# A change to a kernel

A Trainium2 kernel in raw Bass. Each change is traced through the code before it is run; then its result is given, and at the end why.

## The inputs

From the reference program:

~~~python
kernel_name = 'mk_macaron_d2_jaxref_r8_e0b0c8'
~~~

The reference program's inputs, by name, type and shape:

~~~text
L0_attn_x: float32 [4, 512, 128]
L0_attn_wq: float32 [128, 128]
L0_attn_wk: float32 [128, 128]
L0_attn_wv: float32 [128, 128]
L0_attn_out_w: float32 [128, 128]
L0_attn_out_b: float32 [128]
L0_ffn_q_node_w: float32 [15, 128]
L0_ffn_q_node_b: float32 [15]
L0_ffn_q_w1: float32 [16, 128, 64]
L0_ffn_q_b1: float32 [16, 64]
L0_ffn_q_w2: float32 [16, 64, 128]
L0_ffn_q_b2: float32 [16, 128]
L0_ffn_k_node_w: float32 [15, 128]
L0_ffn_k_node_b: float32 [15]
L0_ffn_k_w1: float32 [16, 128, 64]
L0_ffn_k_b1: float32 [16, 64]
L0_ffn_k_w2: float32 [16, 64, 128]
L0_ffn_k_b2: float32 [16, 128]
L0_ffn_v_node_w: float32 [15, 128]
L0_ffn_v_node_b: float32 [15]
L0_ffn_v_w1: float32 [16, 128, 64]
L0_ffn_v_b1: float32 [16, 64]
L0_ffn_v_w2: float32 [16, 64, 128]
L0_ffn_v_b2: float32 [16, 128]
L1_attn_norm_w: float32 [128]
L1_attn_W_in: float32 [128, 512]
L1_attn_conv_w: float32 [256, 4]
L1_attn_conv_b: float32 [256]
L1_attn_W_x: float32 [256, 96]
L1_attn_W_dt: float32 [64, 256]
L1_attn_b_dt: float32 [256]
L1_attn_A_log: float32 [256, 16]
L1_attn_D: float32 [256]
L1_attn_W_out: float32 [256, 128]
L1_ffn_gate_w: float32 [8, 128]
L1_ffn_gate_bias: float32 [8]
L1_ffn_w1: float32 [8, 256, 128]
L1_ffn_w2: float32 [8, 128, 256]
L1_ffn_w3: float32 [8, 256, 128]
L1_ffn_sw1: float32 [256, 128]
L1_ffn_sw2: float32 [128, 256]
L1_ffn_sw3: float32 [256, 128]
~~~

## The kernel

This version passes the check below. Parts that the changes do not touch are left out, as marked.

~~~python
from contextlib import ExitStack
import numpy as np
import concourse.bass as bass
from concourse import mybir
F32 = mybir.dt.float32
F32R = mybir.dt.float32r
BF16 = mybir.dt.bfloat16
ALU = mybir.AluOpType
ACT = mybir.ActivationFunctionType
AX_X = mybir.AxisListType.X
P = 128
T = 512
NT = T // P
BATCHES = 4
PAIRS = BATCHES // 2
LEAVES, LEAF_W, TREES = 16, 64, 3
M1 = LEAVES * LEAF_W // P
STEPS = TREES * M1
EXPERTS, MLPS = 8, 9
MSTEPS = MLPS * 2
MLP_ORDER = [EXPERTS] + list(range(EXPERTS))
HEADS, DH, SLOTS = 16, 8, 6
NSTATE, NHALF = 16, 2
C_RING, C_LOADS = 3, 8
EPS = 1e-5
LEAF_SCALE = float(np.float32(1.0) / np.sqrt(P).astype(np.float32))
HALF_ROOT = float(np.sqrt(np.float32(0.5)))
HEAD_SCALE = float(1.0 / np.sqrt(np.float32(DH)))
LAYERS = ["ffn", "mha", "ffn", "moe", "mamba", "moe"]
UNITS = [(kind, slot) for _ in range(PAIRS) for kind in LAYERS for slot in range(2)]
# ... lines 31 to 51 left out
    for step in range(2 * NS2):
# ... lines 53 to 113 left out
    def __init__(self, sem, kind, per, step=1):
        self.sem, self.kind, self.per, self.step = sem, kind, per, step
        self.made = 0
    def by(self, instruction):
        self.made += 1
        instruction.then_inc(self.sem, self.step)
    def at(self, k, i):
        assert 0 <= k * self.per + i < self.per * COUNT[self.kind]
        return (k * self.per + i + 1) * self.step
    def whole(self):
        assert self.made == self.per * COUNT[self.kind], (self.made, self.per, self.kind)
def program(nc, A, out):
    with ExitStack() as ctx:
        def sb(name, shape, dt=F32, stack=ctx):
            return stack.enter_context(nc.sbuf_tensor(name, shape, dt))
        def sem(name):
            return ctx.enter_context(nc.semaphore(name))
        bank = ctx.enter_context(nc.psum_tensor("bank", [P, 8, T], F32))
# ... lines 132 to 136 left out
        win = [sb(f"win_{s}", [P, 4, P], F32R) for s in "hl"]
# ... lines 138 to 147 left out
        wx = sb("wx", [P, NHALF, 96])
        wdt = sb("wdt", [64, NHALF, P])
        wout = sb("wout", [P, NHALF, P])
# ... lines 151 to 153 left out
        conv_w = col[:, 5:13].rearrange("p (m c) -> p m c", m=NHALF)
        conv_b, b_dt, d_skip = col[:, 13:15], col[:, 15:17], col[:, 17:19]
# ... lines 156 to 158 left out
        ident = sb("ident", [P, P])
# ... lines 160 to 244 left out
        def q_of(h):
            return a_qs[h // 8][:, h % 8 // 2, :]
        def k_of(h):
            return a_ks[h // 8][:, h % 8, :]
# ... lines 249 to 271 stand in the diff
        max_dram = nc.dram_tensor("max_dram", [QUADS, 12, T], BF16, kind="Internal").ap()
        signals = []
        def sig(name, kind, per, step=1):
            signals.append(Signal(sem(name), kind, per, step))
            return signals[-1]
# ... lines 277 to 296 left out
        t_sc = sig("t_sc", "ffn", 1)
        t_bit = sig("t_bit", "ffn", 1)
        t_cnt = sig("t_cnt", "ffn", TREES)
        t_sel = sig("t_sel", "ffn", TREES)
        e_log = sig("e_log", "moe", 1)
        e_sub = sig("e_sub", "moe", 1)
        e_exp = sig("e_exp", "moe", NT)
        e_prt = sig("e_prt", "moe", 1)
# ... lines 305 to 335 left out
        m_hs = sig("m_hs", "moe", MSTEPS)
        m_s2 = sig("m_s2", "moe", MSTEPS)
        m_y = sig("m_y", "moe", 1)
        m_ytr = sig("m_ytr", "moe", 1)
        m_res = sig("m_res", "moe", 1)
# ... lines 341 to 346 left out
        a_fill = sig("a_fill", "pair", 5)
# ... lines 348 to 353 left out
        a_rld = sig("a_rld", "pair", 1, 16)
# ... lines 355 to 365 left out
        a_otr = sig("a_otr", "mha", 4)
        a_norm = sig("a_norm", "mha", 4)
        a_ctr = sig("a_ctr", "mha", 1)
# ... lines 369 to 375 stand in the diff
        n_sil = sig("n_sil", "mamba", 4)
        n_xdb = sig("n_xdb", "mamba", 1)
        n_dtc = sig("n_dtc", "mamba", 1)
# ... lines 379 to 388 left out
        n_poss = sig("n_poss", "mamba", 2)
        n_b0 = sig("n_b0", "mamba", 1, 16)
        n_db0 = sig("n_db0", "mamba", 2)
        n_dts = sig("n_dts", "mamba", 2)
        n_dtxs = sig("n_dtxs", "mamba", 2)
        n_dxt = sig("n_dxt", "mamba", 1)
        n_sxs = sig("n_sxs", "mamba", NSTATE - 1)
        n_das = sig("n_das", "mamba", 2 * NSTATE)
        n_dbs = sig("n_dbs", "mamba", 2 * NSTATE - 2)
        n_scan = sig("n_scan", "mamba", 2 * NSTATE)
        n_hcs = sig("n_hcs", "mamba", 2 * NSTATE)
        n_ya = sig("n_ya", "mamba", 2 * NSTATE)
        n_y = sig("n_y", "mamba", 2)
        n_o = sig("n_o", "mamba", 1)
# ... lines 403 to 409 stand in the diff
            return UNITS[u - 1] == ("mha", 1)
        def ffn_lag(u):
            return FFN_LAG if UNITS[u][1] == 1 else 3 * after_heads(u)
        def norms(u):
            return 2 if UNITS[u][0] == "mamba" else 1
        def scaled_by_act(u):
            return u > 0 and UNITS[u - 1][0] == "mamba"
# ... lines 417 to 424 left out
        def batch_of(u):
            return 2 * (u // PER_PAIR) + UNITS[u][1]
        def smalls(eng):
            eng.wait_ge(small_in, 16 * NSMALL)
# ... lines 429 to 434 stand in the diff
            return (4, 5, 2, 3)[i % 4] if i < RING_OF_4 else 4 + i % 2
        def flat(ap):
            return ap.rearrange("p a b -> p (a b)")
# ... lines 438 to 440 left out
        def _(sp):
            def load(dst, src, signal):
                return sp.dma_start(dst, src).then_inc(signal, 16)
# ... lines 444 to 448 left out
            def head_rows(k, side):
                sp.wait_ge(a_prt.sem, a_prt.at(k, 3 * side + 2))
                if k % 2 == 1:
                    for n in range(2):
                        sp.wait_ge(a_ldq[n].sem, a_ldq[n].at(k - 1, 0))
                        sp.wait_ge(a_ldk[n].sem, a_ldk[n].at(k - 1, 1))
                for slot, n, part in PART_RUNS:
                    for odd in range(2):
# ... lines 457 to 459 left out
                        a_wr.by(sp.dma_start(dst.rearrange("(c d) h t -> (d h) c t", c=n), src))
            def half_queries(k, n):
                sp.wait_ge(a_wr.sem, a_wr.at(k, 5))
                pairs = slice(4 * n, 4 * n + 4)
                a_ldq[n].by(sp.dma_start(a_qs[n][:], stack_dram[0].rearrange("o r h t -> (o r) h t")[:, pairs]))
            def half_keys(k, n):
                sp.wait_ge(a_wr.sem, a_wr.at(k, 11))
                pairs = slice(4 * n, 4 * n + 4)
                for odd in range(2):
                    a_ldk[n].by(sp.dma_start(a_ks[n][64 * odd:64 * odd + 64, odd::2], stack_dram[1, odd][:, pairs]))
            def state_rows(k):
                sp.wait_ge(n_crs.sem, n_crs.at(k, 0))
                n_cwr.by(sp.dma_start(c_dram, n_crow[64:96]))
# ... lines 473 to 478 stand in the diff
                        sp.wait_ge(n_hcs.sem, n_hcs.at(k, 4 * (j - C_RING) + 3))
                    n_cld[j % C_RING].by(sp.dma_start(n_cs[:, j % C_RING],
                                                      c_dram[NSTATE + 2 * j:NSTATE + 2 * j + 2].unsqueeze(0).to_broadcast([P, 2, T])))
            def combine_rows(k, p):
                sp.wait_ge(e_row.sem, e_row.at(k, 0))
                m_cwr.by(sp.dma_start(comb_dram[p], comb[p]))
                sp.wait_ge(m_cwr.sem, m_cwr.at(k, 0))
                for n in range(EXPERTS // 2):
                    if n == 0 and UNITS[UNITS_OF_EXPERTS[k] - 1][0] == "mamba":
                        sp.wait_ge(n_hcs.sem, n_hcs.at(kth[UNITS_OF_EXPERTS[k] - 1], 2 * NSTATE - 1))
                    if p == 0 and n == 3:
                        sp.wait_ge(unit_done, done_before(UNITS_OF_EXPERTS[k]))
                    m_cld[n].by(sp.dma_start(m_c[p][n],
                                             comb_dram[p, 2 * n:2 * n + 2].unsqueeze(0).to_broadcast([P, 2, T])))
            batch(0)
            for dst, name in ((col, "col"), (ident, "ident"), (tree, "tree")):
# ... lines 495 to 497 left out
            load(stage_b[:], A["bias"], bias_in)
# ... lines 499 to 504 left out
            small = [(t[:], name) for t, name in ((owT, "owT"), (wx, "wx"), (wdt, "wdt"), (wout, "wout"),
# ... lines 506 to 515 left out
            for n, what in enumerate(SPLITS):
                if n >= 2:
                    sp.wait_ge(w_lo.sem, w_lo.at(0, n - 2))
                src = A[what] if isinstance(what, str) else A["mw"][:, what * MW1:(what + 1) * MW1]
                w_in[n % 2].by(sp.dma_start(split_src(n), src))
            for u, (kind, p) in enumerate(UNITS):
                k = kth[u]
                if kind == "mha":
                    if p == 0:
                        sp.wait_ge(unit_done, done_before(u))
                        half_queries(k, 1)
                        half_keys(k, 1)
                    for quad in range(QUADS):
                        if p == 0 and quad == 3:
                            sp.wait_ge(a_s2.sem, a_s2.at(k, NS2 // 2 - 1))
                            half_queries(k + 1, 0)
                            half_keys(k + 1, 0)
                        sp.wait_ge(a_mok.sem, a_mok.at(k, quad))
                        if p == 1:
                            sp.wait_ge(a_mld[quad].sem, a_mld[quad].at(k - 1, 1))
                        a_mwr.by(sp.dma_start(max_dram[quad], a_mT))
                        sp.wait_ge(a_mwr.sem, a_mwr.at(k, quad))
# ... lines 538 to 543 left out
                        if p == 1 and quad == 0:
                            sp.wait_ge(a_s2.sem, a_s2.at(k - 1, NS2 - 1))
                            half_queries(k, 1)
                            half_keys(k, 1)
                if kind == "ffn" and u + 1 < NU and UNITS[u + 1][0] == "mha":
# ... lines 549 to 551 left out
                    if k == 0:
                        sp.wait_ge(rows_in, 64)
                        sp.wait_ge(w_lo.sem, w_lo.at(0, len(SPLITS) - 1))
# ... lines 555 to 561 left out
                if kind == "moe" and u % PER_PAIR >= PER_PAIR - 2:
                    if p == 1:
                        for n in range(2):
                            sp.wait_ge(m_res.sem, m_res.at(k - 1 + n, 0))
                            b = batch_of(u - 1 + n)
                            load(out[b].rearrange("t p d -> p t d"), X[:, b], x_out)
            sp.wait_ge(x_out, 16 * BATCHES)
        @block.gpsimd
        def _(pool):
# ... lines 571 to 594 left out
            def hand_over(u, i):
                if u + 1 < NU:
                    prologue(u + 1, stage_at(POOL_STAGES, i, UNITS[u + 1][0], UNITS[u][0]))
            def blank(pair, n):
                for odd in range(2):
                    other = a_ks[n][64 * (1 - odd):64 * (1 - odd) + 64, odd::2]
                    a_fill.by(nc.gpsimd.memset(other.bitcast(F32), 0.0))
                    pool.wait_ge(a_fill.sem, a_fill.at(pair, 2 * n + odd))
# ... lines 603 to 610 left out
            for u, (kind, p) in enumerate(UNITS):
                k = kth[u]
                if kind == "ffn":
                    prologue(u + 1, "guess")
                    if u + 1 < NU and UNITS[u + 1][0] == "mha":
# ... lines 616 to 618 left out
                        blank(kth[u + 1] // 2, 0)
                if kind == "moe":
                    for i in range(MSTEPS):
                        hand_over(u, i - MOE_LAG * p)
                if kind == "mha":
# ... lines 624 to 629 left out
                        if p == 1:
                            pool.wait_ge(a_pv.sem, a_pv.at(k - 1, (11, 15)[n]))
                        a_vok.by(nc.gpsimd.tensor_copy(
                            a_v[:, :, heads, 0:DH], a_vs[:].rearrange("p t (h d) -> p t h d", d=DH)[:, :, heads]))
# ... lines 634 to 642 stand in the diff
                        if i % 4 == 0:
                            pool.wait_ge(n_cld[j % C_RING].sem, n_cld[j % C_RING].at(k, j // C_RING))
                        if i >= 4:
                            pool.wait_ge(n_ya.sem, n_ya.at(k, i - 4))
                        n_hcs.by(nc.gpsimd.tensor_tensor(n_hc[:, i % 4, :], n_h[:, i % 4, :],
                                                         n_cs[:, j % C_RING, i // 2 % 2, :], ALU.mult))
                        if i % 2 == 1:
                            hand_over(u, i // 2)
                unit_end(pool, u)
        @block.scalar
        def _(act):
            def bias_part(first, src):
                b_hi.by(act.activation(parts_b[first:P], src[first:P], ACT.Copy))
            def tree_split(t, which):
                act.wait_ge(fw_in[2 * t + which], 16)
                fw_hi.by(act.activation(fw_part(t, which, 0), stage_fw[:, t, which, :], ACT.Copy))
# ... lines 659 to 664 left out
            r_hi.by(act.activation(rw[0][:], stage_rw, ACT.Copy))
# ... lines 666 to 670 left out
            def prologue(u, stage):
                if u == NU:
                    return
                kind, p = UNITS[u]
                k = kth[u]
                if stage == "norm":
                    act.wait_ge(g_off.sem, g_off.at(kth[u - 1], 0))
                    for t in range(NT):
                        ins = act.activation(xm[p][:, t, :] if kind == "mamba" else xn[:, p, t, :], X[:, batch_of(u), t, :],
                                             ACT.Identity, bias=shift[:, t:t + 1],
                                             scale=rstd[:, norms(u) - 1, t:t + 1])
                    g_xn.by(ins)
                if stage == "high":
                    act.wait_ge(g_tr.sem, g_tr.at(u, 0))
                    g_xh.by(act.activation(xT[0][:, p, :], bank[:, 7, :], ACT.Copy,
                                           scale=norm_w if kind == "mamba" else 1.0))
# ... lines 687 to 699 left out
            def ffn(u, k):
# ... lines 701 to 743 left out
            def probs(k, qt):
# ... lines 745 to 747 left out
                f_prob.by(act.activation(f_p[:, qt % 2, :], bank[:, 5, :], ACT.Exp, bias=f_s[:, 1, qt:qt + 1],
                                         scale=LEAF_SCALE, accum_out=f_s[:, 2, qt:qt + 1]))
# ... lines 750 to 753 left out
            def moe(u, k):
                p = UNITS[u][1]
                for i in range(MSTEPS + 1):
                    if i < MSTEPS:
# ... lines 758 to 760 left out
                        elif i >= 2:
                            act.wait_ge(m_hs.sem, m_hs.at(k, i - 2))
                        m_silu.by(act.activation(m_sl[:, i % 2, :], bank[:, i % 2, :], ACT.Silu))
                    hand_over(u, i - MOE_LAG * p)
                act.wait_ge(m_s2.sem, m_s2.at(k, MSTEPS - 1))
                m_y.by(act.activation(m_yT[:], bank[:, 6, :], ACT.Copy))
            def mha(u, k):
# ... lines 768 to 772 left out
                for s_ in range(NS2):
# ... lines 774 to 784 left out
                    if s_ >= HEAD_LAG[p] + 5 and s_ >= 1:
                        hand_over(u, s_ - HEAD_LAG[p])
                if p == 1:
                    heads_out(k - 1, 2 * QUADS - 1)
            def head_job(k, job, n):
                b = job_bank(HEADS_JOBS.index((job, k % 2, n)))
                if job == "turn":
# ... lines 792 to 794 left out
                    a_mok.by(act.activation(a_mT, bank[0:12, b, 0:T // 2].bitcast(BF16), ACT.Copy))
                if job == "vals":
# ... lines 797 to 799 left out
                    a_vst.by(act.activation(flat(a_vs[:]), bank[:, b, :], ACT.Copy))
                if job == "ctr":
                    act.wait_ge(a_ctr.sem, a_ctr.at(k, 0))
                    a_cok.by(act.activation(a_o[:], bank[:, b, :], ACT.Copy))
            def heads_out(k, quad):
                act.wait_ge(a_pv.sem, a_pv.at(k, NT * quad + NT - 1))
                if quad == QUADS:
                    act.wait_ge(a_out.sem, a_out.at(k, 0))
                elif quad >= 1:
# ... lines 809 to 827 stand in the diff
                for m in range(2):
                    act.wait_ge(n_dtp.sem, n_dtp.at(k, m))
                    n_abss.by(act.activation(n_abs[:, m, :], bank[:, m, :], ACT.Abs, bias=b_dt[:, m:m + 1]))
                act.wait_ge(n_abss.sem, n_abss.at(k, 1))
                n_us.by(act.activation(n_u, n_abs, ACT.Exp, scale=-1.0))
                act.wait_ge(n_us.sem, n_us.at(k, 0))
                for m in range(2):
                    n_lns.by(act.activation(n_ln[:, m], n_u[:, m], ACT.Ln, bias=1.0))
                    n_sqs.by(act.activation(n_sq[:, m], n_u[:, m], ACT.Square, scale=HALF_ROOT))
                for i in range(2):
                    act.wait_ge(n_dts.sem, n_dts.at(k, i))
                    decays(k, i)
# ... lines 840 to 846 stand in the diff
            def decays(k, i):
                if i >= 4:
# ... lines 849 to 859 stand in the diff
                    prologue(u + 1, stage_at(ACT_STAGES, i, UNITS[u + 1][0], UNITS[u][0]))
            for stage in ACT_STAGES.values():
                prologue(0, stage)
# ... lines 863 to 865 left out
            for u, (kind, p) in enumerate(UNITS):
                {"ffn": ffn, "moe": moe, "mha": mha, "mamba": mamba}[kind](u, kth[u])
                unit_end(act, u)
        @block.vector
        def _(dve):
            V = nc.vector
            def bias_rest(first, src, n):
                dve.wait_ge(b_hi.sem, b_hi.at(0, n))
                b_lo.by(V.tensor_tensor(rest_b[first:P], src[first:P], parts_b[first:P], ALU.subtract))
            def tree_split(t, which):
                dve.wait_ge(fw_hi.sem, fw_hi.at(0, 2 * t + which))
                fw_lo.by(V.tensor_tensor(fw_part(t, which, 1), stage_fw[:, t, which, :],
                                         fw_part(t, which, 0).bitcast(F32), ALU.subtract))
            def first_splits(stage):
                if stage == "stats":
                    dve.wait_ge(early_in, 16 * NEARLY)
                    dve.wait_ge(r_hi.sem, r_hi.at(0, 0))
                    V.tensor_tensor(rw[1][:], stage_rw, rw[0][:].bitcast(F32), ALU.subtract)
                if stage == "rows":
# ... lines 885 to 891 left out
            def step(ins):
                steps[0] += 1
                ins.then_inc(dve_step, 1)
                dve.wait_ge(dve_step, steps[0])
            def newton(u):
                w = norms(u)
                y, v, z, to = (a[:, 0:w] for a in (y0, ve, y2, rstd))
# ... lines 899 to 912 left out
            def prologue(u, stage):
# ... lines 914 to 925 left out
                if stage == "rows":
# ... lines 927 to 929 left out
                    scale = rstd[:, norms(u) - 1]
# ... lines 931 to 934 left out
                        ins = V.tensor_scalar(xm[p][:, t, :] if kind == "mamba" else xn[:, p, t, :],
                                              X[:, batch_of(u), t, :], mv[:, t, 0:1], scale[:, t:t + 1],
                                              ALU.subtract, ALU.mult)
# ... lines 938 to 940 left out
                    g_xl.by(V.scalar_tensor_tensor(xT[1][:, p, :], bank[:, 7, :], norm_w if kind == "mamba" else 1.0,
                                                   xT[0][:, p, :].bitcast(F32), ALU.mult, ALU.subtract))
# ... lines 943 to 998 left out
            def add_rows(b, src, scale=1.0):
                return V.scalar_tensor_tensor(flat(X[:, b]), src, scale, flat(X[:, b]), ALU.mult, ALU.add)
            def ffn(u, k, p):
# ... lines 1002 to 1057 left out
            def moe(u, k, p):
# ... lines 1059 to 1109 left out
            def rotate(k, p, side, c):
# ... lines 1111 to 1115 left out
                a_took.by(V.scalar_tensor_tensor((full, other)[c], bank[:, 7, :], HEAD_SCALE if side == 0 else 1.0,
                                                 rope[:, c, :], ALU.mult, ALU.mult))
                if c == 1:
                    dve.wait_ge(a_took.sem, a_took.at(k, 2 * side + 1))
                    a_rotd.by(V.tensor_tensor(full, full, other, ALU.add))
            def residual(k, p, side, c):
                dve.wait_ge(a_prt.sem, a_prt.at(k, 3 * side + c))
                a_res.by(V.tensor_tensor(a_rot(p)[0], a_rot(p)[0], a_parts[:, c, :], ALU.subtract))
            def head_job(k, job, n, batch):
                if job == "rows":
                    normalise(k, n)
                if job == "out":
                    dve.wait_ge(a_out.sem, a_out.at(k, 0))
                    a_fin.by(add_rows(batch, bank[:, job_bank(HEADS_JOBS.index((job, k % 2, n))), :]))
# ... lines 1130 to 1138 left out
            def max_parts(k, quad):
                dve.wait_ge(a_m1.sem, a_m1.at(k, quad * NS1 + NS1 - 1))
                step(V.tensor_copy(a_mp[:, quad, :, 0, :], a_mx[:, quad]))
                step(V.tensor_tensor(a_mr[:], a_mx[:, quad], a_mp[:, quad, :, 0, :], ALU.subtract))
# ... lines 1143 to 1187 stand in the diff
                    n_db0.by(V.tensor_tensor(drive(m), n_dtx[:, m], n_brow, ALU.mult))
                for i in range(2 * NSTATE):
                    if i < 2:
                        dve.wait_ge(n_db0.sem, n_db0.at(k, i))
                    else:
                        dve.wait_ge(n_dbs.sem, n_dbs.at(k, i - 2))
                    dve.wait_ge(n_das.sem, n_das.at(k, i))
                    if i >= 4:
# ... lines 1196 to 1213 stand in the diff
            for stage in DVE_STAGES.values():
                prologue(0, stage)
                first_splits(stage)
            for u, (kind, p) in enumerate(UNITS):
                {"ffn": ffn, "moe": moe, "mha": mha, "mamba": mamba}[kind](u, kth[u], p)
                unit_end(dve, u)
        @block.tensor
        def _(pe):
            mm = nc.tensor.matmul
            pe.wait_ge(early_in, 16 * NEARLY)
            def product(dst, w, x, start=True, stop=True):
                mm(dst, w[0], x[0], start=start, stop=False)
                mm(dst, w[0], x[1], start=False, stop=False)
                return mm(dst, w[1], x[0], start=False, stop=stop)
            def xs(p):
                return [xT[0][:, p, :], xT[1][:, p, :]]
            def rows(dst, src, idn):
                for t in range(NT):
                    ins = nc.tensor.transpose(dst(t), src(t), idn)
                return ins
            def back(b, src):
                return rows(lambda t: bank[:, b, t * P:(t + 1) * P], lambda t: src[:, t * P:(t + 1) * P], ident[:])
            def prologue(u, stage):
                if u == NU:
                    return
                kind, p = UNITS[u]
                k = kth[u]
                if stage == "turn":
                    pe.wait_ge(g_xn.sem, g_xn.at(u, 0))
                    src = xm[p] if kind == "mamba" else xn[:, p]
                    g_tr.by(rows(lambda t: bank[:, 7, t * P:(t + 1) * P], lambda t: src[:, t, :], ident[:]))
                if kind == "ffn":
# ... lines 1246 to 1274 left out
            def ready(u):
                kind, p = UNITS[u]
                pe.wait_ge(g_xl.sem, g_xl.at(u, 0))
            def ffn(u, k, p):
# ... lines 1279 to 1350 left out
            def moe(u, k, p):
# ... lines 1352 to 1355 left out
                for i in range(MSTEPS + 2):
                    if i < MSTEPS:
# ... lines 1358 to 1360 left out
                        elif i >= 2:
                            pe.wait_ge(m_hs.sem, m_hs.at(k, i - 2))
                        m_a.by(product(bank[:, i % 2, :], [mw[c][:, e, m, :] for c in range(2)], x))
                        m_b.by(product(bank[:, 2 + i % 2, :], [mw[c][:, e, 2 + m, :] for c in range(2)], x))
                    if i >= 2:
                        i2 = i - 2
                        e, m = MLP_ORDER[i2 // 2], i2 % 2
                        pe.wait_ge(m_hs.sem, m_hs.at(k, i2))
# ... lines 1369 to 1379 left out
            def rows_of_y(k):
                pe.wait_ge(m_y.sem, m_y.at(k, 0))
                m_ytr.by(back(7, m_yT))
            def mha(u, k, p):
# ... lines 1384 to 1388 left out
                for s_ in range(NS2 + 3 * p):
                    at = NS2 * p + s_
                    if s_ < NS2:
                        g, kt, pair = s_ // (2 * NT), s_ // 2 % NT, s_ % 2
# ... lines 1393 to 1436 left out
            def head_job(k, job, n):
# ... lines 1438 to 1440 left out
                if job == "vals":
                    pe.wait_ge(g_xl.sem, g_xl.at(UNITS_OF_HEADS[k], 0))
                    p = k % 2
                    for t in range(NT):
                        ins = product(bank[:, b, t * P:(t + 1) * P], [xT[c][:, p, t * P:(t + 1) * P] for c in range(2)],
                                      [aw[c][:, 4, :] for c in range(2)])
                    a_vpr.by(ins)
                if job == "slot":
# ... lines 1449 to 1452 left out
                    for c in range(nh):
                        h = 4 * quad + h0 + c
                        mm(bank[:, b, c * w:(c + 1) * w], q_of(h)[:, qt * P:(qt + 1) * P], k_of(h)[:, 0:w],
                           start=True, stop=False)
                        ins = mm(bank[:, b, c * w + qt * P:(c + 1) * w], identb, mask_qk, start=False, stop=True)
                    a_s1.by(ins)
                if job == "turn":
                    pe.wait_ge(a_mpt.sem, a_mpt.at(k, n))
                    tr = bank[0:12, b, 0:T // 2].bitcast(BF16)
                    a_mtr.by(rows(lambda t: tr[:, t * P:(t + 1) * P], lambda t: flat(a_mp[:, n, t]), identb))
                if job == "rows":
                    pe.wait_ge(a_osb.sem, a_osb.at(k, n))
                    a_otr.by(back(b, a_o))
                if job == "ctr":
                    pe.wait_ge(a_norm.sem, a_norm.at(k, QUADS - 1))
                    a_ctr.by(rows(lambda t: bank[:, b, t * P:(t + 1) * P], lambda t: a_rows[:, t, :], ident[:]))
                if job == "out":
                    pe.wait_ge(a_cok.sem, a_cok.at(k, 0))
# ... lines 1471 to 1502 stand in the diff
                    pe.wait_ge(n_dtxs.sem, n_dtxs.at(k, m))
                    ins = rows(lambda t: dtx_rows(t)[:, m * P:(m + 1) * P],
                               lambda t: n_dtx[:, m, t * P:(t + 1) * P], ident[:])
# ... lines 1506 to 1532 stand in the diff
            for stage in PE_STAGES.values():
                prologue(0, stage)
            for u, (kind, p) in enumerate(UNITS):
                {"ffn": ffn, "moe": moe, "mha": mha, "mamba": mamba}[kind](u, kth[u], p)
# ... lines 1537 to 1595 left out
def layouts(a):
# ... lines 1597 to 1604 left out
    fw1, fw2, bias = zeros(P, TREES, M1 * P), zeros(P, TREES, M1, P), const["bias"]
# ... lines 1606 to 1634 left out
    for at, name in ((13, "conv_b"), (15, "b_dt"), (17, "D")):
        col[:, at:at + 2] = a[f"L1_attn_{name}"].reshape(NHALF, P).T
    d["gate_b"] = np.broadcast_to(a["L1_ffn_gate_bias"], (P, EXPERTS))
    d.update(fw1=fw1.reshape(P, -1), fw2=fw2.reshape(P, -1), bias=bias, rw=rw, col=col, mw=mw.reshape(P, -1), mw2=mw2)
# ... lines 1639 to 1655 left out
~~~

## The check

Each version is built for the chip and then run in the instruction-level simulator with its race detector on. The run must end, and the outputs must be finite and agree with the reference within bounds. A version can fail by a data race, a semaphore race, a deadlock, NaN or inf, wrong values, a read of memory that it has not written, or a refusal by the build. The simulator fills memory that was never written with NaN and refuses most reads of bytes that still belong to an earlier tile.

## Change 1, to the kernel above

~~~diff
--- before.py
+++ after.py
@@ -249,23 +249,24 @@
         def a_rot(p):
             return [xn[:, b].rearrange("p t d -> p (t d)") for b in (p, 1 - p)]
         s = ExitStack()
+        n_dt = sb("n_dt", [P, NHALF, T], F32, s)
+        n_part = [sb("n_part0", [P, 4, T], F32, s)]
+        n_hc = sb("n_hc", [P, 4, T], F32, s)
+        n_h = sb("n_h", [P, 4, T], F32, s)
+        n_da = sb("n_da", [P, 4, T], F32, s)
+        n_part.append(sb("n_part1", [P, 4, T], F32, s))
         n_xp = sb("n_xp", [P, NHALF, T + 4], F32, s)
-        n_xc = sb("n_xc", [P, NHALF, T], F32, s)
-        n_sz = sb("n_sz", [P, NHALF, T], F32, s)
-        n_dt = sb("n_dt", [P, NHALF, T], F32, s)
-        n_da = sb("n_da", [P, 4, T], F32, s)
-        n_h = sb("n_h", [P, 4, T], F32, s)
-        n_hc = sb("n_hc", [P, 4, T], F32, s)
-        n_sx = sb("n_sx", [P, 2, NT, NHALF * P], F32, s)
         n_cs = sb("n_cs", [P, C_RING, 2, T], F32, s)
         n_bT = sb("n_bT", [P, NT, NSTATE], F32, s)
         s.close()
-        n_dtx = n_xp[:, :, 0:T]
+        n_xc, n_sz = ([n_part[p][:, c:c + 2] for p in range(2)] for c in (0, 2))
+        n_pos, n_cor = ([n_part[1 - p][:, c:c + 2] for p in range(2)] for c in (0, 2))
+        n_sx = [n_part[1 - p][:].rearrange("p (s q) t -> p s (q t)", s=2).rearrange("p s (c d) -> p s c d", c=NT)
+                for p in range(2)]
+        n_dtx = n_xp[:, :, 4:4 + T]
         n_brow = n_cs[:, 2, 0, :]
-        n_cv, n_dtr, n_crow = n_hc[:, 0:2, :], n_hc[0:64, 2, :], n_hc[:, 3, :]
-        n_abs, n_u, n_ln, n_sq, n_db = n_h[:, 0:2], n_h[:, 2:4], n_da[:, 0:2], n_da[:, 2:4], n_da[:, 0:2]
-        n_pos, n_cor = (n_sx[:, c].rearrange("p c d -> p (c d)").rearrange("p (m t) -> p m t", m=NHALF)
-                        for c in range(2))
+        n_dtr, n_crow, n_db = n_hc[0:64, 0, :], n_hc[:, 1, :], n_hc[:, 2:4, :]
+        n_abs, n_u, n_ln, n_sq = n_h[:, 0:2], n_h[:, 2:4], n_da[:, 0:2], n_da[:, 2:4]
         stack_dram = nc.dram_tensor("stack_dram", [2, 2, P // 2, HEADS // 2, T], BF16, kind="Internal").ap()
         comb_dram = nc.dram_tensor("comb_dram", [2, EXPERTS, T], F32, kind="Internal").ap()
         c_dram = nc.dram_tensor("c_dram", [2 * NSTATE, T], F32, kind="Internal").ap()
@@ -369,7 +370,7 @@
         a_cok = sig("a_cok", "mha", 1)
         a_out = sig("a_out", "mha", 1)
         n_in = sig("n_in", "mamba", 4)
-        n_fill = sig("n_fill", "mamba", 1)
+        n_fill = sig("n_fill", "pair", 1)
         n_xps = sig("n_xps", "mamba", 2)
         n_cvs = sig("n_cvs", "mamba", 1)
         n_cvp = sig("n_cvp", "mamba", 1)
@@ -403,7 +404,7 @@
         kth = [sum(1 for v in UNITS[:u] if v[0] == UNITS[u][0]) for u in range(len(UNITS))]
         NU = len(UNITS)
         def runs_on(u):
-            return UNITS[u] in (("ffn", 0), ("moe", 0), ("mha", 0), ("mha", 1)) or after_experts(u + 1)
+            return UNITS[u] in (("ffn", 0), ("moe", 0), ("mha", 0), ("mha", 1), ("mamba", 0)) or after_experts(u + 1)
         def after_experts(u):
             return 0 < u < NU and UNITS[u - 1] == ("moe", 1)
         def after_heads(u):
@@ -429,6 +430,8 @@
             eng.wait_ge(init_done, 1)
         def drive(i):
             return bank[:, (0, 1, 6)[i % 3], :]
+        def gate_bank(p, m):
+            return bank[:, (2 + m, (7, 6)[m])[p], :]
         def dtx_rows(c):
             return bank[:, 4 + c // 2, c % 2 * NHALF * P:(c % 2 + 1) * NHALF * P]
         def job_bank(i):
@@ -473,6 +476,8 @@
                 sp.wait_ge(n_cwr.sem, n_cwr.at(k, 0))
                 n_b0.by(sp.dma_start(n_brow, c_dram[0:1].to_broadcast([P, T])))
                 for j in range(C_LOADS):
+                    if j == 1 and k % 2 == 1:
+                        sp.wait_ge(n_hcs.sem, n_hcs.at(k - 1, 2 * NSTATE - 1))
                     if j == 2:
                         sp.wait_ge(n_db0.sem, n_db0.at(k, 1))
                     if j >= C_RING:
@@ -634,9 +639,10 @@
                     if p == 1:
                         prologue(u + 1, "guess")
                 if kind == "mamba":
-                    if after_experts(u):
-                        pool.wait_ge(m_hs.sem, m_hs.at(kth[u - 1], MSTEPS - 1))
-                    n_fill.by(nc.gpsimd.memset(n_xp[:, :, 0:3], 0.0))
+                    if p == 0:
+                        n_fill.by(nc.gpsimd.memset(n_xp[:, :, 0:3], 0.0))
+                    else:
+                        pool.wait_ge(n_o.sem, n_o.at(k - 1, 0))
                     for i in range(2 * NSTATE):
                         pool.wait_ge(n_scan.sem, n_scan.at(k, i))
                         j = i // 4
@@ -809,19 +815,22 @@
                     act.wait_ge(a_otr.sem, a_otr.at(k, quad - 1))
                 a_osb.by(act.activation(a_o[:], bank[:, 6, :], ACT.Copy))
             def mamba(u, k):
+                p = UNITS[u][1]
+                def gate(m):
+                    act.wait_ge(n_in.sem, n_in.at(k, 2 + m))
+                    n_sil.by(act.activation(n_sz[p][:, m, :], gate_bank(p, m), ACT.Silu))
                 for m in range(2):
                     act.wait_ge(n_in.sem, n_in.at(k, m))
-                    n_xps.by(act.activation(n_xp[:, m, 3:3 + T], bank[:, m, :], ACT.Copy))
-                for m in range(2):
-                    act.wait_ge(n_in.sem, n_in.at(k, 2 + m))
-                    n_sil.by(act.activation(n_sz[:, m, :], bank[:, 2 + m, :], ACT.Silu))
-                for m in range(2):
-                    if m == 0:
-                        act.wait_ge(n_cvs.sem, n_cvs.at(k, 0))
-                        n_sil.by(act.activation(n_xc[:, m, :], n_cv[:, m, :], ACT.Silu))
-                    else:
-                        act.wait_ge(n_cvp.sem, n_cvp.at(k, 0))
-                        n_sil.by(act.activation(n_xc[:, m, :], bank[:, 5, :], ACT.Silu, bias=conv_b[:, 1:2]))
+                    n_xps.by(act.activation(n_xp[:, m, 3:3 + T], bank[:, 4 + m, :], ACT.Copy))
+                gate(0)
+                if p == 0:
+                    gate(1)
+                act.wait_ge(n_cvs.sem, n_cvs.at(k, 0))
+                n_sil.by(act.activation(n_xc[p][:, 0], n_xc[p][:, 0], ACT.Silu))
+                act.wait_ge(n_cvp.sem, n_cvp.at(k, 0))
+                n_sil.by(act.activation(n_xc[p][:, 1], bank[:, 5, :], ACT.Silu, bias=conv_b[:, 1:2]))
+                if p == 1:
+                    gate(1)
                 act.activation(preload, half[:, 0, 0:NT], ACT.Exp)
                 act.wait_ge(n_xdb.sem, n_xdb.at(k, 0))
                 n_dtc.by(act.activation(n_dtr, bank[0:64, 4, :], ACT.Copy))
@@ -840,7 +849,7 @@
                 act.wait_ge(n_dxt.sem, n_dxt.at(k, 0))
                 for n in range(NSTATE):
                     if n + 1 < NSTATE:
-                        inputs(k, n + 1)
+                        inputs(k, p, n + 1)
                         decays(k, 2 * n + 2)
                         decays(k, 2 * n + 3)
                     hand_over(u, n - 1)
@@ -849,11 +858,11 @@
                     act.wait_ge(n_scan.sem, n_scan.at(k, i - 4))
                 n_das.by(act.activation(n_da[:, i % 4, :], n_dt[:, i % 2, :], ACT.Exp,
                                         scale=amat[:, i % 2, i // 2:i // 2 + 1]))
-            def inputs(k, n):
+            def inputs(k, p, n):
                 if n >= 3:
                     act.wait_ge(n_dbs.sem, n_dbs.at(k, 2 * n - 5))
                 for c in range(NT):
-                    ins = act.activation(n_sx[:, n % 2, c, :], dtx_rows(c), ACT.Copy, scale=n_bT[:, c, n:n + 1])
+                    ins = act.activation(n_sx[p][:, n % 2, c, :], dtx_rows(c), ACT.Copy, scale=n_bT[:, c, n:n + 1])
                 n_sxs.by(ins)
             def hand_over(u, i):
                 if u + 1 < NU:
@@ -1143,45 +1152,62 @@
                 step(V.tensor_copy(a_mp[:, quad, :, 1, :], a_mr[:]))
                 step(V.tensor_tensor(a_mx[:, quad], a_mr[:], a_mp[:, quad, :, 1, :], ALU.subtract))
                 a_mpt.by(V.tensor_copy(a_mp[:, quad, :, 2, :], a_mx[:, quad]))
-            def mamba(u, k, p):
-                b = batch_of(u)
+            def own_rows(p, b):
                 for t in range(NT):
                     ins = V.tensor_scalar(xn[:, p, t, :], X[:, b, t, :], mv[:, t, 0:1], rstd[:, 0, t:t + 1],
                                           ALU.subtract, ALU.mult)
                 step(ins)
                 V.tensor_tensor(X[:, b], X[:, b], xn[:, p], ALU.add)
-                dve.wait_ge(n_fill.sem, n_fill.at(k, 0))
+            def convolve(k, p):
+                to = n_xc[p][:, 0]
+                dve.wait_ge(n_fill.sem, n_fill.at(k // 2, 0))
                 dve.wait_ge(n_xps.sem, n_xps.at(k, 0))
-                step(V.tensor_scalar(n_cv[:, 0, :], n_xp[:, 0, 0:T], conv_w[:, 0, 0:1], conv_b[:, 0:1],
-                                        ALU.mult, ALU.add))
+                step(V.tensor_scalar(to, n_xp[:, 0, 0:T], conv_w[:, 0, 0:1], conv_b[:, 0:1], ALU.mult, ALU.add))
                 for c in range(1, 4):
-                    ins = V.scalar_tensor_tensor(n_cv[:, 0, :], n_xp[:, 0, c:c + T], conv_w[:, 0, c:c + 1],
-                                                 n_cv[:, 0, :], ALU.mult, ALU.add)
+                    ins = V.scalar_tensor_tensor(to, n_xp[:, 0, c:c + T], conv_w[:, 0, c:c + 1], to, ALU.mult, ALU.add)
                     if c < 3:
                         step(ins)
                 n_cvs.by(ins)
+            def gated(k, p, m):
+                dve.wait_ge(n_ya.sem, n_ya.at(k, 2 * NSTATE - 2 + m))
+                step(V.scalar_tensor_tensor(n_db[:, m, :], n_xc[p][:, m, :], d_skip[:, m:m + 1], bank[:, 2 + m, :],
+                                            ALU.mult, ALU.add))
+                n_y.by(V.tensor_tensor(n_db[:, m], n_db[:, m], n_sz[p][:, m], ALU.mult))
+            def add_states(k, p, b):
+                dve.wait_ge(n_o.sem, n_o.at(k, 0))
+                return add_rows(b, bank[:, (7, 6)[p], :])
+            def mamba(u, k, p):
+                b = batch_of(u)
+                if p == 0:
+                    own_rows(p, b)
+                convolve(k, p)
                 if after_experts(u):
                     mixed(kth[u - 1], batch_of(u - 1))
+                if p == 1:
+                    own_rows(p, b)
+                    gated(k - 1, 0, 0)
                 dve.wait_ge(n_xdb.sem, n_xdb.at(k, 0))
                 n_crs.by(V.tensor_copy(n_crow[64:96], bank[64:96, 4, :]))
+                if p == 1:
+                    gated(k - 1, 0, 1)
                 for m in range(2):
                     dve.wait_ge(n_abss.sem, n_abss.at(k, m))
-                    n_poss.by(V.tensor_scalar(n_pos[:, m], bank[:, m, :], b_dt[:, m:m + 1], 0.0, ALU.add, ALU.max))
+                    n_poss.by(V.tensor_scalar(n_pos[p][:, m], bank[:, m, :], b_dt[:, m:m + 1], 0.0, ALU.add, ALU.max))
                 dve.wait_ge(n_btp.sem, n_btp.at(k, 0))
                 n_bts.by(V.tensor_copy(flat(n_bT[:]), bank[:, 5, 0:NT * NSTATE]))
                 dve.wait_ge(n_us.sem, n_us.at(k, 0))
                 dve.wait_ge(n_poss.sem, n_poss.at(k, 1))
-                step(V.tensor_scalar(n_cor, n_u, 1.0, -1.0, ALU.add, ALU.add))
-                step(V.tensor_tensor(n_pos, n_pos, n_u, ALU.add))
+                step(V.tensor_scalar(n_cor[p], n_u, 1.0, -1.0, ALU.add, ALU.add))
+                step(V.tensor_tensor(n_pos[p], n_pos[p], n_u, ALU.add))
                 dve.wait_ge(n_sil.sem, n_sil.at(k, 3))
                 for m in range(2):
                     dve.wait_ge(n_lns.sem, n_lns.at(k, m))
-                    step(V.tensor_tensor(n_cor[:, m], n_ln[:, m], n_cor[:, m], ALU.subtract))
+                    step(V.tensor_tensor(n_cor[p][:, m], n_ln[:, m], n_cor[p][:, m], ALU.subtract))
                     dve.wait_ge(n_sqs.sem, n_sqs.at(k, m))
-                    step(V.scalar_tensor_tensor(n_cor[:, m], n_sq[:, m], -1.0, n_cor[:, m], ALU.mult, ALU.max))
-                    n_dts.by(V.scalar_tensor_tensor(n_dt[:, m], n_cor[:, m], 0.0, n_pos[:, m], ALU.min, ALU.add))
+                    step(V.scalar_tensor_tensor(n_cor[p][:, m], n_sq[:, m], -1.0, n_cor[p][:, m], ALU.mult, ALU.max))
+                    n_dts.by(V.scalar_tensor_tensor(n_dt[:, m], n_cor[p][:, m], 0.0, n_pos[p][:, m], ALU.min, ALU.add))
                     dve.wait_ge(n_dts.sem, n_dts.at(k, m))
-                    n_dtxs.by(V.tensor_tensor(n_dtx[:, m], n_dt[:, m], n_xc[:, m], ALU.mult))
+                    n_dtxs.by(V.tensor_tensor(n_dtx[:, m], n_dt[:, m], n_xc[p][:, m], ALU.mult))
                 dve.wait_ge(n_b0.sem, n_b0.at(k, 0))
                 for m in range(2):
                     dve.wait_ge(n_dtxs.sem, n_dtxs.at(k, m))
@@ -1196,18 +1222,17 @@
                         dve.wait_ge(n_hcs.sem, n_hcs.at(k, i - 4))
                     n_scan.by(V.tensor_tensor_scan(n_h[:, i % 4, :], n_da[:, i % 4, :], drive(i), 0.0,
                                                    ALU.mult, ALU.add))
+                    if i == 1 and p == 1:
+                        step(add_states(k - 1, 0, b - 1))
                     if i % 2 == 1:
                         hand_over(u, i // 2)
+                if p == 0:
+                    return
                 for at in range(NSTATE, NSTATE + 2):
                     hand_over(u, at)
-                dve.wait_ge(n_scan.sem, n_scan.at(k, 2 * NSTATE - 1))
                 for m in range(2):
-                    dve.wait_ge(n_ya.sem, n_ya.at(k, 2 * NSTATE - 2 + m))
-                    step(V.scalar_tensor_tensor(n_db[:, m, :], n_xc[:, m, :], d_skip[:, m:m + 1], bank[:, 2 + m, :],
-                                                   ALU.mult, ALU.add))
-                    n_y.by(V.tensor_tensor(n_db[:, m], n_db[:, m], n_sz[:, m], ALU.mult))
-                dve.wait_ge(n_o.sem, n_o.at(k, 0))
-                add_rows(b, bank[:, 6, :])
+                    gated(k, p, m)
+                add_states(k, p, b)
             def hand_over(u, i):
                 if u + 1 < NU:
                     prologue(u + 1, stage_at(DVE_STAGES, i, UNITS[u + 1][0], UNITS[u][0]))
@@ -1471,32 +1496,71 @@
                     for t in range(NT):
                         ins = mm(bank[:, b, t * P:(t + 1) * P], a_o[:, t * P:(t + 1) * P], owT[:], start=True, stop=True)
                     a_out.by(ins)
-            def mamba(u, k, p):
-                x = xs(p)
-                ready(u)
-                for n in range(4):
-                    n_in.by(product(bank[:, n, :], [win[c][:, n, :] for c in range(2)], x))
-                    if n == 1 and after_experts(u):
-                        rows_of_y(kth[u - 1])
+            def project(k, p, n):
+                to = bank[:, 4 + n, :] if n < 2 else gate_bank(p, n - 2)
+                n_in.by(product(to, [win[c][:, n, :] for c in range(2)], xs(p)))
+            def convolve(k):
                 pe.wait_ge(n_xps.sem, n_xps.at(k, 1))
-                pe.wait_ge(n_fill.sem, n_fill.at(k, 0))
+                pe.wait_ge(n_fill.sem, n_fill.at(k // 2, 0))
                 for c in range(4):
                     ins = mm(bank[:, 5, :], taps[:, c, :], n_xp[:, 1, c:c + T], start=c == 0, stop=c == 3)
                 n_cvp.by(ins)
+            def back_to_scan(k, p, i):
+                n, m = divmod(i, NHALF)
+                pe.wait_ge(n_sxs.sem, n_sxs.at(k, n - 1))
+                if i >= 3:
+                    pe.wait_ge(n_scan.sem, n_scan.at(k, i - 3))
+                n_dbs.by(rows(lambda t: drive(i)[:, t * P:(t + 1) * P],
+                              lambda t: n_sx[p][:, n % 2, t, m * P:(m + 1) * P], ident[:]))
+            def gather(k, i):
+                pe.wait_ge(n_hcs.sem, n_hcs.at(k, i))
+                n_ya.by(mm(bank[:, 2 + i % 2, :], ident[:], n_hc[:, i % 4, :], start=i < 2, stop=i >= 2 * NSTATE - 2))
+            def out_of_states(k, p):
+                pe.wait_ge(n_y.sem, n_y.at(k, 1))
+                if p == 0:
+                    pe.wait_ge(n_sil.sem, n_sil.at(k + 1, 0))
+                for t in range(NT):
+                    for m in range(2):
+                        ins = mm(bank[:, (7, 6)[p], t * P:(t + 1) * P], n_db[:, m, t * P:(t + 1) * P], wout[:, m, :],
+                                 start=m == 0, stop=m == 1)
+                n_o.by(ins)
+            def mamba(u, k, p):
+                last = 2 * NSTATE - 1
+                if p == 0:
+                    ready(u)
+                    project(k, p, 0)
+                    project(k, p, 1)
+                    if after_experts(u):
+                        rows_of_y(kth[u - 1])
+                    project(k, p, 2)
+                    project(k, p, 3)
+                    convolve(k)
+                else:
+                    project(k, p, 2)
+                    convolve(k)
+                    gather(k - 1, last - 3)
+                    gather(k - 1, last - 2)
+                    pe.wait_ge(n_scan.sem, n_scan.at(k - 1, last - 2))
+                    project(k, p, 3)
                 if after_experts(u):
                     pe.wait_ge(m_res.sem, m_res.at(kth[u - 1], 0))
                 for m in range(2):
-                    pe.wait_ge(n_sil.sem, n_sil.at(k, 2 + m))
-                    ins = mm(bank[0:96, 4, :], wx[:, m, :], n_xc[:, m, :], start=m == 0, stop=m == 1)
+                    pe.wait_ge(n_sil.sem, n_sil.at(k, 2 - p + m))
+                    ins = mm(bank[0:96, 4, :], wx[:, m, :], n_xc[p][:, m, :], start=m == 0, stop=m == 1)
                 n_xdb.by(ins)
+                if p == 1:
+                    gather(k - 1, last - 1)
+                    gather(k - 1, last)
                 pe.wait_ge(n_dtc.sem, n_dtc.at(k, 0))
                 for m in range(2):
                     n_dtp.by(mm(bank[:, m, :], wdt[:, m, :], n_dtr, start=True, stop=True))
                 for c in range(NT):
                     for m in range(2):
-                        ins = mm(bank[:, 5, c * NSTATE:(c + 1) * NSTATE], n_xc[:, m, c * P:(c + 1) * P],
+                        ins = mm(bank[:, 5, c * NSTATE:(c + 1) * NSTATE], n_xc[p][:, m, c * P:(c + 1) * P],
                                  wx[:, m, 64:64 + NSTATE], start=m == 0, stop=m == 1)
                 n_btp.by(ins)
+                if p == 1:
+                    out_of_states(k - 1, 0)
                 pe.wait_ge(n_bts.sem, n_bts.at(k, 0))
                 pe.wait_ge(n_crs.sem, n_crs.at(k, 0))
                 for m in range(NHALF):
@@ -1506,27 +1570,25 @@
                 n_dxt.by(ins)
                 pe.wait_ge(n_poss.sem, n_poss.at(k, 1))
                 pe.wait_ge(n_abss.sem, n_abss.at(k, 1))
-                for i in range(2 * NSTATE + 4):
-                    n, m = divmod(i, NHALF)
-                    if 1 <= n < NSTATE:
-                        pe.wait_ge(n_sxs.sem, n_sxs.at(k, n - 1))
-                        if i >= 3:
-                            pe.wait_ge(n_scan.sem, n_scan.at(k, i - 3))
-                        n_dbs.by(rows(lambda t: drive(i)[:, t * P:(t + 1) * P],
-                                      lambda t: n_sx[:, n % 2, t, m * P:(m + 1) * P], ident[:]))
+                for i in range(2, last + 1):
+                    back_to_scan(k, p, i)
+                    if p == 0 and i >= last - 1:
+                        if i == last - 1:
+                            ready(u + 1)
+                        project(k + 1, 1, i + 1 - last)
                     if i >= 4:
-                        pe.wait_ge(n_hcs.sem, n_hcs.at(k, i - 4))
-                        n_ya.by(mm(bank[:, 2 + m, :], ident[:], n_hc[:, i % 4, :], start=n == 2, stop=n == NSTATE + 1))
-                    if m == 1:
-                        hand_over(u, n - 1)
+                        gather(k, i - 4)
+                    if i % 2 == 1:
+                        hand_over(u, i // 2 - 1)
+                if p == 0:
+                    return
+                for i in range(last + 1, last + 5):
+                    gather(k, i - 4)
+                    if i % 2 == 1:
+                        hand_over(u, i // 2 - 1)
                 hand_over(u, NSTATE + 1)
                 hand_over(u, NSTATE + 2)
-                pe.wait_ge(n_y.sem, n_y.at(k, 1))
-                for t in range(NT):
-                    for m in range(2):
-                        ins = mm(bank[:, 6, t * P:(t + 1) * P], n_db[:, m, t * P:(t + 1) * P], wout[:, m, :],
-                                 start=m == 0, stop=m == 1)
-                n_o.by(ins)
+                out_of_states(k, p)
             def hand_over(u, i):
                 if u + 1 < NU:
                     prologue(u + 1, stage_at(PE_STAGES, i, UNITS[u + 1][0], UNITS[u][0]))
~~~

### Trace

1. Hunks in order.
 - Allocation: `n_part0/1`, reordered buffers, per-`p` views; `n_dtx` shifts to column 4; `n_db` moves into `n_hc`, and `n_dtr`, `n_crow` move within it.
 - `n_fill` becomes per pair; `runs_on` gains `("mamba", 0)`.
 - `gate_bank`: banks 2,3 for p=0 and 7,6 for p=1.
 - SP: an `n_hcs` wait at `j == 1`.
 - Pool: fill only at p=0, its `m_hs` wait gone; p=1 waits `n_o(k-1)`.
 - ACT: `n_xps` reads banks 4,5; the gates are reordered; `inputs` takes `p`.
 - DVE: helpers split out, and the p=0 tail moves into unit p=1.
 - PE: projections 0,1 of p=1 move into p=0's last trips; gathers 28..31 and the output product move into p=1.

2. Space. Old bytes: 4128+3*4096+4*8192+12288+256 = 61728. New: 4096+5*8192+4128+12288+256 = 61728. `n_cs` starts at 49184 in both (old 4128+12288+32768, new 45056+4128). So the loads that overlay `n_cs` keep their place. `n_xp` moves from 0 to 45056.

3. Views. `n_sx[p]`: (s q)=4, q*t=1024, c=4, d=256, legal. Slot 0 is `n_part[1-p][:,0:2]`, slot 1 is `[:,2:4]`. So `n_sx[0]` slot 0 is `n_xc[1]`, slot 1 is `n_sz[1]`. `n_dtx` spans columns 4..515 of 516; the convolution reads 0..514 with x in 3..514. The zeros in 0..2 survive p=0, which makes one fill per pair enough.

4. Does p=1's convolution overwrite `n_sx[0]` still being read? DVE writes `n_part1[:,0]` after `n_xps(k,0)`, thus after `project(k+1,1,0)` at i=30. Slot 0 is last read by trips 28 and 29, earlier on PE, whose matmuls complete in program order according to the Trainium skill's TensorE page. Trips 30,31 read slot 1; `gate(0)` writes it after `n_in(k,2)`, issued after trip 31. Ordered.

5. `n_xp` reuse: ACT writes 3..514 for p=1 after that same projection. `n_dtx` readers are the `n_dxt` transposes (earlier on PE) and `n_db0` on DVE, which precedes scan 27; `back_to_scan(30)` waits `n_scan(27)`. Closed.

6. Banks 4,5 at i=30,31: ACT's last `dtx_rows` read is `inputs(15)`; `back_to_scan(30)` waits `n_sxs.at(k, 14)`, exactly that. Then `convolve` waits `n_xps(k,1)` before bank 5, and `wx` waits `n_sil`. For p=1 the silus run gate0, xc0, xc1, gate1, so `2 - p + m` = 1,2 names xc0, xc1; for p=0 it is 2,3. Both right.

7. Banks 6,7 as p=1 gates. Bank 7 follows `ready(u + 1)`, so DVE's last read of it is over. Bank 6 is drive for i%3==2, last i=29; PE waits `n_scan.at(k - 1, last - 2)` = 29. p=1's drive(2) comes after `n_sxs(k,0)`, later on ACT's FIFO than `gate(1)`. `out_of_states(k-1,0)` writes bank 7 after `n_sil(k+1,0)`, which is gate0. Next, the moe prologue's turn on bank 7: it needs rows from X, which the DVE finishes in `step(add_states(k - 1, 0, b - 1))` before any `hand_over`.

8. Banks 0..3. p=1's `n_dtp` writes 0,1 after `gather(k-1,31)`, which waits `n_hcs` 31, hence scans 30 and 31. Gathers 0..27 run in p=0, 28,29 before the second gate projection, 30,31 after `n_xdb`; `stop` falls on 30,31. Group k restarts banks 2,3 at `n_hcs(k,0)`, behind `gated(k-1,0,·)` on DVE.

9. `n_hc` slots at p=1. `n_dtr` (slot 0) and `n_crow` (slot 1) are written after `n_xdb(k)`, which follows gathers 28,29 reading those slots. `n_db` slots 2,3 are written after `n_ya` 30 and 31. Pool writes slots 0..3 only after `n_o(k-1,0)`, behind `n_dtp`; slot 1's DMA read is closed because scan 0 needs `n_b0`, issued after `n_cwr`.

10. `n_h`, `n_da`, `n_dt`: `n_abs` follows `n_dtp`, behind all `n_hcs(k-1)`. Decays 0,1 wait `n_dts`, past the reads of `n_ln` and `n_sq`. `n_pos[1]`, `n_cor[1]` lie over `n_xc[0]`, `n_sz[0]`; both `gated(k-1,0,m)` come first on DVE, and its waits in `step` and on `n_poss.at(k, 1)` cover their reads. ACT's `n_sx[1]` waits `n_dxt`, which follows `n_dtxs`, past the last `n_cor` read.

11. SP at p=1. `n_b0` overwrites ring slot 2 (j=5, `n_hcs` 20..23) and j=0 overwrites slot 0 (24..27); `n_crs(k)` implies `n_hcs` 28. j=1 overwrites slot 1 (28..31): the new wait for 31 covers it. The `c_dram` rewrite is behind the j=7 load, which Pool awaited at i=28.

12. Cycle at the boundary? DVE `gated(k-1,0,0)` waits gather 30, after `n_xdb(k)`, which needs xc0 from `n_cvs`, already issued by DVE. Pool finishes 28..31 of k-1 before waiting `n_o`. ACT's `gate(1)` needs gathers 28,29 and scan 29, all available. No cycle there.

13. Does `ready(u + 1)` at PE i=30 starve? By then PE has run hand-overs to 13, and DVE those to 14 after scan 29; scan 30 needs `back_to_scan(30)`, just issued. If a stage for a mamba-to-mamba pair sat later, PE would wait for ever. The stage tables and `stage_at` are left out. ACT's hand-overs in a mamba unit already ended at 14, so its stages fit by then; nothing printed shows a late one.

14. The fill: `m_hs` wait removed. `n_xp` was at 0 and is now at 45056; the moe buffers lying there are left out. A wait keyed to the old address can rightly vanish with the move, but no printed line proves it. `n_xps` itself follows `n_in`, behind the final `m_hs` waits on PE. `convolve` writing `n_part0[:,0]` before `mixed` similarly depends on where `m_yT` lies, also not printed.

15. Signals: `n_in` 4, `n_sil` 4, `n_ya` 32, `n_dbs` 30, `n_y` 2, `n_o` 1 per unit, in k order; `n_fill` 1 per pair. Operands: at most one PSUM tensor input per DVE instruction; Pool touches only SBUF.

16. Weighing: every visible reuse is ordered. The riskiest new access is p=1's convolution and gates over `n_sx[0]`, closed by `project` following trips 30 and 31 and by `n_in`. Remaining doubt lies in the fill's unseen overlay (a race) and unseen stage indices (a deadlock). The forecast is a pass.

Verdict before the run: it passes the check (chance of passing: 69 in 100).

### Result

The version passed the check. It also gave the right result on a Trainium2 chip.

## Why change 1 passed

A near version failed with a data race:

~~~text
RaceCondition: Single-core race (core 0)
WRITE(n_cs) without proper synchronization with prior op READ(n_cs) which is Pool instruction #70, but this WRITE is only synchronized with Pool instructions through #69. The current op is SDMA packets on HWDGE queue of SP (qSPDynamicHW) engines 0,1,2,3,4,5,6,7,8,9,10,11,12,13,14,15 (#125 on engine 0).
Prior Instruction I-621 :  PL TensorTensor wait:S[n_ya]>=28 out=[dt.float32@n_hc_set+1536:[[2048, 128], [1, 512]]] in=[dt.float32@n_h_set+1536:[[2048, 128], [1, 512]], dt.float32@n_cs_set+1536:[[3072, 128], [1, 512]]] op=AluOpType.mult  update:S[n_hcs]++1
[cut]
~~~

From that version to this one:

~~~diff
--- before.py
+++ after.py
@@ -255,6 +255,6 @@
         n_h = sb("n_h", [P, 4, T], F32, s)
         n_da = sb("n_da", [P, 4, T], F32, s)
+        n_part.append(sb("n_part1", [P, 4, T], F32, s))
         n_xp = sb("n_xp", [P, NHALF, T + 4], F32, s)
-        n_part.append(sb("n_part1", [P, 4, T], F32, s))
         n_cs = sb("n_cs", [P, C_RING, 2, T], F32, s)
         n_bT = sb("n_bT", [P, NT, NSTATE], F32, s)
@@ -477,4 +477,6 @@
                 n_b0.by(sp.dma_start(n_brow, c_dram[0:1].to_broadcast([P, T])))
                 for j in range(C_LOADS):
+                    if j == 1 and k % 2 == 1:
+                        sp.wait_ge(n_hcs.sem, n_hcs.at(k - 1, 2 * NSTATE - 1))
                     if j == 2:
                         sp.wait_ge(n_db0.sem, n_db0.at(k, 1))
~~~

The place most exposed is ring slot 1 of `n_cs` when the second mamba unit of a pair starts its loads. Pool trips 28 to 31 of the first unit have `j = 7`, and 7 % 3 = 1, so they read the slot that the second unit's load `j == 1` overwrites.

The near version lacked the wait on that load. Its message pins the pair. `wait:S[n_ya]>=28` is `n_ya.at(0, 27)`, so the reader is trip 31 of unit k = 0, and `n_cs_set+1536` is slot 1, second half. The SP write was ordered only through Pool #69, which is trip 30. The code gives that bound: SP starts at `n_crs`, which DVE issues after `gated(k - 1, 0, 0)`, which waits `n_ya` index 30, which follows `n_hcs` index 30. Nothing covered trip 31.

`sp.wait_ge(n_hcs.sem, n_hcs.at(k - 1, 2 * NSTATE - 1))` asks for 32 at k = 1, so trip 31 has finished before SP issues the load. The rule is in the message: a write must be ordered after the prior read. The Trainium skill's DMA page adds that DMA engines do not wait on semaphores; here the wait stands on the issuing sequencer.

The trace in hindsight. Step 11 decided it: it names slot 1, trips 28..31 and the new wait for 31, which is the near version's race. No step's conclusion is false. Step 7 has one slip of index: inside the call `out_of_states(k - 1, 0)` the wait `n_sil.at(k + 1, 0)` is the first silu of unit k, so it is `n_sil(k,0)`, and that is gate0 as the step says. Step 11's "`n_crs(k)` implies `n_hcs` 28" is a weaker bound than the code gives, which is 30, and it suffices for slot 0. Steps 13 and 14 rested on left-out lines: the stage tables, and the memory under the fill and `m_yT`. The pass shows no deadlock and no race there in the simulator, and the chip run gave the right result.

To carry over. When a unit's tail is made to overlap the next unit, take each ring slot's first reload, which the in-unit ring wait skips, and check that a wait covers the previous unit's very last read of that slot, not the one before it.
